# A change to a kernel

A Trainium2 kernel in raw Bass. Each change is traced through the code before it is run; then its result is given, and at the end why.

## The inputs

From the reference program:

~~~python
kernel_name = 'mk_prb_d1_jaxref_r4_0e6463'
~~~

The reference program's inputs, by name, type and shape:

~~~text
L0_attn_x: float32 [4, 2048, 256]
L0_attn_Wq: float32 [256, 256]
L0_attn_Wk: float32 [256, 256]
L0_attn_Wv: float32 [256, 256]
L0_attn_Wo: float32 [256, 256]
L0_ffn_w_gate: float32 [704, 256]
L0_ffn_w_up: float32 [704, 256]
L0_ffn_w_down: float32 [256, 704]
~~~

## The kernel

This version passes the check below. Parts that the changes do not touch are left out, as marked.

~~~python
from contextlib import ExitStack
import numpy as np
import concourse.bass as bass
from concourse import mybir
from concourse.bass import ds
ALU = mybir.AluOpType
ACT = mybir.ActivationFunctionType
F32 = mybir.dt.float32
I32 = mybir.dt.int32
BF16 = mybir.dt.bfloat16
AX = mybir.AxisListType
P = 128
BATCH, SEQ, DIM, HEADS, INNER = 4, 2048, 256, 16, 704
HEAD = DIM // HEADS
KT = DIM // P
GROUP = 512
GT = GROUP // P
TILES = BATCH * SEQ // P
GROUPS = BATCH * SEQ // GROUP
HG = 4
HGS = HEADS // HG
GU = 2 * INNER
IT = -(-INNER // P)
FP4_BLOCK = 16
FP4_DOWN = 1.0 - 2.0 ** -21
LN_EPS = 1e-5
MASK = -3.0e38
# ... lines 28 to 30 left out
ROWS_M = ROWS + PARTS
VW = 2 * HEAD
QB = SEQ // GROUP
# ... lines 34 to 44 left out
        self.eng, self.sem, self.base, self.n = eng, sem, 0, 0
    def enter(self, base):
        self.base, self.n = base, 0
    def __call__(self, ins):
        self.n += 1
        ins.then_inc(self.sem, 1)
        self.eng.wait_ge(self.sem, self.base + self.n)
def loop(nc, eng, count):
    return nc.Fori(0, count, engines=[eng.engine], hint_back_edge=True)
# ... lines 54 to 75 stand in the diff
    blocks = src.rearrange("p (n b) -> p n b", b=FP4_BLOCK)
    link(nc.vector.tensor_reduce(amax, blocks, AX.X, ALU.max, apply_absolute_value=True))
    link(nc.vector.tensor_scalar(nscale, amax, -1.0 / 6.0, -1e-12, ALU.mult, ALU.min))
    link(nc.vector.reciprocal(inv, nscale))
    return nc.vector.scalar_tensor_tensor(out=scaled.rearrange("p (n b) -> p n b", b=FP4_BLOCK), in0=blocks,
                                          scalar=-FP4_DOWN, in1=inv.unsqueeze(2).broadcast_to(shape),
                                          op0=ALU.mult, op1=ALU.mult)
def fp4_rounded(nc, link, scaled, magic, nscale, out):
    shape = [out.shape[0], out.shape[1] // FP4_BLOCK, FP4_BLOCK]
    link(nc.vector.scalar_tensor_tensor(out=scaled, in0=magic, scalar=1.25 * MAGIC, in1=scaled,
                                        op0=ALU.max, op1=ALU.add))
    link(nc.vector.scalar_tensor_tensor(out=scaled, in0=magic, scalar=1.25 * MAGIC, in1=scaled,
                                        op0=ALU.max, op1=ALU.subtract))
    return nc.vector.tensor_tensor(out.rearrange("p (n b) -> p n b", b=FP4_BLOCK),
                                   scaled.rearrange("p (n b) -> p n b", b=FP4_BLOCK),
                                   nscale.unsqueeze(2).broadcast_to(shape), ALU.mult)
FP4_LINKS = 5
def norm_ffn_qkv(nc, d, x_all, woT, identf):
    with ExitStack() as ctx:
        def sb(name, shape, dtype=F32):
            return ctx.enter_context(nc.sbuf_tensor(name, shape, dtype))
        def sem(name):
            return ctx.enter_context(nc.semaphore(name))
        gu = ctx.enter_context(nc.psum_tensor("gu", [P, 2, 3 * 512], F32))
        misc = ctx.enter_context(nc.psum_tensor("misc", [P, 2, 512], F32))
        wqkvT = sb("wqkvT_sb", [P, KT, 3 * DIM])
        wguT = sb("wguT", [P, KT, GU])
        wdT = sb("wdT", [P, IT, DIM])
# ... lines 104 to 110 left out
        xq = sb("xq", [P, GT, DIM])
        xT = sb("xT", [P, 2 * KT, GROUP])
        silu = sb("silu", [P, 2, INNER])
        hid = sb("hid", [P, INNER])
        hq = sb("hq", [P, 2, IT * P])
        hT = sb("hT", [P, 2, IT, P])
        amax = sb("amax", [P, 6 * DIM // FP4_BLOCK])
        scale = sb("scale", [P, 6 * DIM // FP4_BLOCK])
        inv = sb("inv", [P, 6 * DIM // FP4_BLOCK])
        nscale = sb("nscale", [P, 2, INNER // FP4_BLOCK])
        scaled = sb("scaled", [P, 2, INNER])
        magic = sb("magic", [P, 2, INNER])
        raw = sb("raw", [P, 4, GROUP])
        turned = sb("turned", [P, 4, GROUP])
        cs = sb("cs", [P, 2, GROUP])
        parts = sb("parts", [P, PARTS, 4, GROUP], BF16)
        vt = sb("vt", [P, HGS, GT, HG, VW])
        wd_raw = sb("wd_raw", [P, KT, INNER])
        wgu_raw = parts[:].rearrange("p a b c -> p (a b c)").bitcast(F32)[:, 0:GU // P * DIM].rearrange(
# ... lines 130 to 141 stand in the diff
        xn_ready = sem("xn_ready")
        scaled_ready = sem("scaled_ready")
        magic_ready = sem("magic_ready")
        xq_ready = sem("xq_ready")
        bank_full = [sem("bank_full0"), sem("bank_full1")]
        bank_free = [sem("bank_free0"), sem("bank_free1")]
        gu_full = sem("gu_full")
        gu_free = sem("gu_free")
        silu_ready = sem("silu_ready")
        hq_ready = sem("hq_ready")
        turned_ready = sem("turned_ready")
        cs_loaded = sem("cs_loaded")
        rope_ready = sem("rope_ready")
        part1_ready = sem("part1_ready")
        rest_ready = sem("rest_ready")
        part2_ready = sem("part2_ready")
        part3_ready = sem("part3_ready")
        parts_stored = sem("parts_stored")
        v_stored = sem("v_stored")
# ... lines 161 to 171 stand in the diff
            step = [("gu", 0, 0), ("v", 1, 0), ("gu", 1, 0), ("gu", 2, 0), *turned_hidden(0), ("gu", 3, 0), ("v", 2, 0),
                    ("down", 0, 0), ("v", 3, 0), *turned_hidden(1), ("h0", 2, 0), ("x", 0, 1), ("h1", 2, 0), ("x", 1, 1),
                    ("down", 1, 0), ("qk", 0, 1), ("qk", 1, 1), ("qk", 2, 1), ("down", 2, 0), ("h0", 3, 0),
                    ("xq", 0, 1), ("h1", 3, 0), ("qk", 3, 1), ("v", 0, 1), ("down", 3, 0), ("xq", 1, 1)]
            return [job for job in step if more or not job[2]]
        def numbered(step):
            return {job: n for n, job in enumerate(job for job in step if job[0] != "gu")}
        LEAD = len(lead)
        job_no = {None: numbered(lead), True: numbered(jobs(True)), False: numbered(jobs(False))}
        BANK_JOBS = len(job_no[True]) // 2
        assert len(job_no[True]) % 2 == 0
        def bank_use(g, more, job):
            n = job_no[more][job]
# ... lines 185 to 191 stand in the diff
        def wait_taken(eng, g, more, job):
            bank, uses = bank_use(g, more, job)
            eng.wait_ge(bank_free[bank], uses + 2)
        def wait_last_taken(eng, g, more, jobs):
            last = {job_no[more][job] % 2: job for job in sorted(jobs, key=lambda job: job_no[more][job])}
            for job in last.values():
                wait_taken(eng, g, more, job)
        @block.sync
        def _(sp):
            xr = d["x"].rearrange("(t p) k -> p t k", p=P)
            wr = d["w_gu"].rearrange("(r p) k -> p r k", p=P)
            sp.dma_start(x_all[:, 0:GT, :], xr[:, 0:GT, :]).then_inc(x_first, 16)
# ... lines 204 to 214 stand in the diff
            def store_part(g, p):
                for f in range(4):
                    first = HEAD // 2 * (f % 2)
                    place = (PARTS - 1 - p if f // 2 else p) * HEAD + first
                    dst = d["qkp"][f // 2, :, ds(g, 1), place:place + HEAD // 2].rearrange(
                        "h g e a c -> h (g e a) c")
                    sp.dma_start(dst, parts[:, p, f, :]).then_inc(parts_stored, 16)
            def group(g, more):
                if more:
                    await_on(sp, sp_passed, turned_ready, g + 2)
                    angles(g + 1)
                await_on(sp, sp_passed, part1_ready, g + 1)
                store_part(g, 0)
                for t in range(1, GT):
                    wait_taken(sp, g, more, ("v", t, 0))
                    sp.sem_inc(sp_passed, 1)
                sp.dma_start(d["vscr"][:, ds(g, 1)].rearrange("h g p c -> p (h g) c"),
                             vt[:].rearrange("p h t a b -> p h (t a b)")).then_inc(v_stored, 16)
                await_on(sp, sp_passed, part2_ready, g + 1)
                store_part(g, 1)
# ... lines 235 to 266 stand in the diff
                    if t >= HALF:
                        wait_taken(pe, g - 1, True, ("xq", 1, 1))
                    pe.wait_ge(gu_free, group * GT + t + 1)
                    for c0 in range(0, GU, 512):
                        w = min(512, GU - c0)
                        for k in range(KT):
                            mm = nc.tensor.matmul(gu[:, t % 2, c0:c0 + w], xT[:, KT + k, t * P:(t + 1) * P],
                                                  wguT[:, k, c0:c0 + w], start=(k == 0), stop=(k == KT - 1))
                    mm.then_inc(gu_full, 1)
                    return
                b, uses = bank_use(g, more, (kind, t, ahead))
                bank = misc[:, b, :]
                if kind == "x":
# ... lines 280 to 285 stand in the diff
                    pe.wait_ge(hq_ready, group * GT + t + 1)
                elif kind == "down":
                    wait_last_taken(pe, g, more, turned_hidden(t))
                pe.wait_ge(bank_free[b], uses + 1)
                if kind in ("x", "xq"):
                    for c in range(KT * HALF):
                        src = (xn if kind == "x" else xq)[:, t * HALF + c % HALF, (c // HALF) * P:(c // HALF + 1) * P]
                        mm = nc.tensor.transpose(bank[:, c * P:(c + 1) * P], src, identf[:])
                elif kind == "qk":
                    for k in range(KT):
                        mm = nc.tensor.matmul(bank, wqkvT[:, k, t * P:(t + 1) * P], xT[:, k, :],
                                              start=(k == 0), stop=(k == KT - 1))
                elif kind == "v":
# ... lines 299 to 304 stand in the diff
                                                 hq[:, t % 2, i * P:(i + 1) * P], identf[:])
                else:
                    for i in range(IT):
# ... lines 308 to 315 stand in the diff
                    job(g, True, kind, t, ahead)
            for kind, t, ahead in jobs(False):
                job(GROUPS - 1, False, kind, t, ahead)
        @block.scalar
        def _(act):
            def norm(g, t):
                nc.scalar.activation(xn[:, t, :], x_all[:, ds(g * GT + t, 1), :].rearrange("p a b -> p (a b)"),
                                     ACT.Identity, scale=rstd[:, ds(g * GT + t, 1)],
                                     bias=nmr[:, ds(g * GT + t, 1)]).then_inc(xn_ready, 1)
# ... lines 325 to 345 stand in the diff
                wait_full(act, g, more, (kind, t, ahead))
                if kind in ("x", "xq"):
                    k0 = 0 if kind == "x" else KT
                    dst = xT[:, k0:k0 + KT, t * HALF * P:(t + 1) * HALF * P]
                    src = bank.rearrange("p (k c) -> p k c", c=HALF * P)
                elif kind == "qk":
                    if t == 0:
                        act.wait_ge(rest_ready, group + 1)
                    dst, src = raw[:, t, :], bank
                elif kind == "v":
                    if t == 0:
# ... lines 357 to 362 stand in the diff
                    dst = hT[:, t % 2, 4:IT, :]
                    src = bank[:, 0:(IT - 4) * P].rearrange("p (k c) -> p k c", c=P)
                nc.scalar.copy(dst, src).then_inc(bank_free[bank_use(g, more, (kind, t, ahead))[0]], 1)
            def magnitude(n, par, w):
                act.wait_ge(scaled_ready, n + 1)
                nc.scalar.activation(magic[:, par, 0:w], scaled[:, par, 0:w], ACT.Abs, scale=MAGIC).then_inc(magic_ready, 1)
            def group(g, more):
                def taken(kind, *tiles, ahead=0):
                    for t in tiles:
                        if more or not ahead:
                            take(g, more, kind, t, ahead)
                def norms(*tiles):
# ... lines 375 to 377 left out
                def gate(t):
                    act.wait_ge(gu_full, g * GT + t + 1)
                    nc.scalar.activation(silu[:, t % 2, :], gu[:, t % 2, 0:INNER], ACT.Silu).then_inc(silu_ready, 1)
# ... lines 381 to 399 left out
                nc.scalar.copy(parts[:, 0, :, :], raw[:]).then_inc(part1_ready, 1)
# ... lines 401 to 413 left out
                taken("qk", 0, 1, ahead=1)
                act.wait_ge(rest_ready, g + 2)
                nc.scalar.copy(parts[:, 1, :, :], turned[:]).then_inc(part2_ready, 1)
                taken("qk", 2, ahead=1)
                taken("h0", 3)
                taken("xq", 0, ahead=1)
                taken("h1", 3)
                magnitude_x(1)
# ... lines 422 to 431 stand in the diff
            group(GROUPS - 1, False)
        @block.gpsimd
        def _(pool):
            nc.gpsimd.memset(vt[:], 1.0).then_inc(pads_set, 1)
            for s, n in ((bank_free[0], 1), (bank_free[1], 1), (gu_free, 2), (turned_ready, 1), (rope_ready, 1),
                         (rest_ready, 1), (part3_ready, 1), (parts_stored, 1), (v_stored, 1)):
                pool.sem_inc(s, n)
# ... lines 439 to 457 stand in the diff
                nc.vector.tensor_tensor(sd, even[:, :, 1], odd[:, :, 1], ALU.subtract)
                link(nc.vector.tensor_tensor(v, even[:, :, 2], odd[:, :, 2], ALU.add))
                nc.vector.tensor_scalar(m, m, 0.5, None, ALU.mult)
                nc.vector.tensor_scalar(v, v, 1.0 / DIM, LN_EPS, ALU.mult, ALU.add)
                link(nc.vector.scalar_tensor_tensor(out=sd, in0=sd, scalar=0.25, in1=sd, op0=ALU.mult, op1=ALU.mult))
                nc.vector.tensor_tensor(v, v, sd, ALU.add).then_inc(var_ready, 1)
            def reciprocals(tiles, done):
                m, sd, v, r, n = (a[:, tiles.start:tiles.stop] for a in (mean, std, var, rstd, nmr))
                dve.wait_ge(std_ready, done)
                link(nc.vector.reciprocal(r, sd))
                link(nc.vector.tensor_tensor(n, r, r, ALU.mult))
                link(nc.vector.tensor_tensor(n, n, v, ALU.mult))
                link(nc.vector.tensor_scalar(n, n, -0.5, 1.5, ALU.mult, ALU.add))
# ... lines 471 to 485 stand in the diff
                fp4_scaled(nc, link, src, amax[:, 0:b], nscale[:, par, 0:b], inv[:, 0:b],
                           scaled[:, par, 0:w]).then_inc(scaled_ready, 1)
            def rounded_to(n, par, out):
                w = out.shape[1]
                dve.wait_ge(magic_ready, n + 1)
                return fp4_rounded(nc, link, scaled[:, par, 0:w], magic[:, par, 0:w],
                                   nscale[:, par, 0:w // FP4_BLOCK], out)
            def halves_of(a, half):
                return a[:, half * HALF:(half + 1) * HALF, :].rearrange("p t k -> p (t k)")
            def scale_x(g, n, half):
                dve.wait_ge(xn_ready, g * GT + HALF * (half + 1))
                scaled_to(n, half, halves_of(xn, half))
            def round_x(n, half, before=None):
                if before is not None and not half:
                    wait_full(dve, before - 1, True, ("xq", 1, 1))
                rounded_to(n, half, halves_of(xq, half)).then_inc(xq_ready, 1)
            LOW, HIGH = slice(0, 4, 2), slice(1, 4, 2)
            def spread(c, n):
                return cs[:, c, :].unsqueeze(1).broadcast_to([P, n, GROUP])
            def rope_products(g, more):
                before, ahead = (None, 0) if more is None else (g - 1, 1)
                wait_last_taken(dve, before, more, [("qk", f, ahead) for f in range(4)])
# ... lines 508 to 511 left out
                nc.vector.tensor_tensor(raw[:], raw[:], spread(0, 4), ALU.mult).then_inc(turned_ready, 1)
            def rope_sums(g):
                dve.wait_ge(turned_ready, g + 2)
                nc.vector.tensor_tensor(raw[:, LOW, :], raw[:, LOW, :], turned[:, LOW, :], ALU.subtract)
                nc.vector.tensor_tensor(raw[:, HIGH, :], raw[:, HIGH, :], turned[:, HIGH, :],
                                        ALU.add).then_inc(rope_ready, 1)
            def second_rest(g):
                dve.wait_ge(part1_ready, g + 1)
                nc.vector.tensor_tensor(turned[:], raw[:], parts[:, 0, :, :], ALU.subtract).then_inc(rest_ready, 1)
            def third_part(g):
                dve.wait_ge(part2_ready, g + 1)
                nc.vector.tensor_tensor(parts[:, 2, :, :], turned[:], parts[:, 1, :, :],
                                        ALU.subtract).then_inc(part3_ready, 1)
            def scale_h(g, t):
# ... lines 526 to 528 left out
                nc.vector.tensor_tensor(hid[:], silu[:, t % 2, :], gu[:, t % 2, INNER:GU], ALU.mult).then_inc(gu_free, 1)
                dve.wait_ge(gu_free, g * GT + t + 3)
                scaled_to(n, t % 2, hid[:])
            def round_h(g, more, t):
                if t >= 2:
                    wait_full(dve, g, more, ("h1", t - 2, 0))
                rounded_to(g * QUANTISED + HALVES + t, t % 2, hq[:, t % 2, 0:INNER]).then_inc(hq_ready, 1)
            def add_down(g, more, t):
                b, _ = bank_use(g, more, ("down", t, 0))
# ... lines 538 to 550 stand in the diff
            def group(g, more):
                link.enter(g * per_group + first)
                ahead = g * QUANTISED + HALVES + GT
                rope_sums(g)
                scale_h(g, 0)
                round_h(g, more, 0)
                scale_h(g, 1)
                scale_h(g, 2)
                round_h(g, more, 1)
# ... lines 560 to 580 left out
def attention_plan():
    tiles, n = [], 0
# ... lines 583 to 610 left out
    plan, rows, outs, scored, at = [], [], 0, 0, 0
# ... lines 612 to 641 left out
def load_sums(sp, d, dst, b, loaded):
    for qb in range(QB):
        src = d["oscr"][:, b * QB + qb].rearrange("h (k r) c -> h k r c", r=VW)[:, :, HEAD, :]
        sp.dma_start(dst[qb * HEADS:(qb + 1) * HEADS, :], src).then_inc(loaded, 16)
# ... lines 646 to 649 left out
def load_turned(eng, d, dst, g, k, loaded):
    for h in range(HGS // KT):
        src = d["oscr"][k * HGS // KT + h, g].rearrange("(k r) c -> k r c", r=VW)[:, 0:HEAD, :]
        rows = slice(h * HG * HEAD, (h + 1) * HG * HEAD)
        eng.dma_start(dst[rows, k, :], src).then_inc(loaded, 16)
# ... lines 655 to 658 left out
def split_recips(pool, nc, links, base, rest, parts):
    nc.gpsimd.tensor_copy(parts[0], rest).then_inc(links, 1)
    pool.wait_ge(links, base + 1)
    nc.gpsimd.tensor_tensor(rest, rest, parts[0], ALU.subtract).then_inc(links, 1)
# ... lines 663 to 666 left out
def attention(nc, d, identf, qs0, ks0, ahead, sums, pickb, recips):
    plan, STEPS = attention_plan()
    HEAD_STEPS = HG * STEPS
    SCORE_SLOTS, TILE_SLOTS, PROB_STEPS = 3, 4, 2 * WEIGH_STEPS
# ... lines 671 to 685 left out
    with ExitStack() as ctx:
        def sb(name, shape, dtype=F32):
            return ctx.enter_context(nc.sbuf_tensor(name, shape, dtype))
        def sem(name):
            return ctx.enter_context(nc.semaphore(name))
        score = ctx.enter_context(nc.psum_tensor("score", [P, SCORE_SLOTS, GROUP], F32))
        acc = ctx.enter_context(nc.psum_tensor("acc", [P, GROUP], F32))
# ... lines 693 to 712 left out
        q_loaded = [[sem(f"q_loaded{i}_{c}") for c in range(QB)] for i in range(2)]
        k_loaded = [[sem(f"k_loaded{i}_{c}") for c in range(QB)] for i in range(2)]
# ... lines 715 to 736 left out
        sp_passed = sem("sp_passed2")
        block = ctx.enter_context(nc.Block())
        @block.sync
        def _(sp):
            def stack(buf, which, it, c, loaded):
                src = d["qkp"][which].rearrange("h g e a c -> (h g) e a c")[ds(it * QB + c, 1)].rearrange(
                    "a e h c -> (a e) h c")
                row = 0
                for parts in range(PARTS, 0, -1):
                    first = (PARTS - parts) * HEAD if which else 0
                    sp.dma_start(buf[row:row + parts * HEAD, :, c * GROUP:(c + 1) * GROUP],
                                 src[first:first + parts * HEAD]).then_inc(loaded, 16)
                    row += parts * HEAD
            def v_load(par, it):
                src = d["vscr"].rearrange("h g p c -> (h g) p c")[ds(it * QB, QB)]
                sp.dma_start(vs[par][:].rearrange("p g t h e -> p g (t h e)"),
                             src.rearrange("g p c -> p g c")).then_inc(v_loaded[par], 16)
# ... lines 754 to 759 left out
            def store(it, e):
                qb = e[1]
                await_on(sp, sp_passed, acc_taken, it * QB + qb + 2)
                dst = d["oscr"].rearrange("h g p c -> (h g) p c")[ds(it * QB + qb, 1)]
                sp.dma_start(dst.rearrange("a p c -> (a p) c"), acc_sb[:, qb % 2, :]).then_inc(out_stored[qb % 2], 16)
            def place_row(it, par, more, e):
                n, _ = place(it, more, e)
                await_on(sp, sp_passed, tile_taken, n + 1 + TILE_SLOTS)
# ... lines 768 to 777 left out
            def iteration(it, par, more):
                last = QB - 1
                for e in plan:
                    if e[0] == "row" and (more or not e[-1]):
                        place_row(it, (par + e[-1]) % 2, more, e)
                    elif e[0] == "out":
                        store(it, e)
                        if more is False and e[1] == 1:
                            for stored in out_stored:
                                await_on(sp, sp_passed, stored, it * (QB // 2 * 16) + 1)
                            await_on(sp, sp_passed, scores_ready, it * HEAD_STEPS)
# ... lines 789 to 793 left out
                    elif e[0] == "scores" and e[1] % HG == HG - 1 and more is True:
                        n, qb, kb = e[2:5]
                        if n == last_step[qb]:
                            await_on(sp, sp_passed, scores_ready, it * HEAD_STEPS + HG * (n + 1))
                            stack(qs[par], 0, it + 2, qb, q_loaded[par][qb])
                        if qb == last and kb % GT == GT - 1:
                            await_on(sp, sp_passed, scores_ready, it * HEAD_STEPS + HG * (n + 1))
                            stack(ks[par], 1, it + 2, kb // GT, k_loaded[par][kb // GT])
                if more is True:
                    await_on(sp, sp_passed, pv_done, it * STEPS + STEPS + PROB_STEPS)
# ... lines 804 to 809 left out
            await_on(sp, sp_passed, pick_ready, 1)
            await_on(sp, sp_passed, recips_split, 1)
            for p in range(PARTS):
                sp.dma_start(batch_recips(d, p, slice(0, BATCH - 1)), sum_parts[:, p, :, :]).then_inc(recips_stored, 16)
            await_on(sp, sp_passed, recips_stored, PARTS * 16)
            for b in range(BATCH - 2):
                load_recips(sp, d, recips[:, b * QB:(b + 1) * QB, :], b, recips_loaded)
            await_on(sp, sp_passed, ahead_loaded, len(ahead) * HGS * 16)
            await_on(sp, sp_passed, recips_loaded, (BATCH - 2) * PARTS * 16)
            await_on(sp, sp_passed, out_stored[0], ITERS * QB // 2 * 16 + 1)
            await_on(sp, sp_passed, out_stored[1], ITERS * QB // 2 * 16 + 1)
        @block.tensor
        def _(pe):
# ... lines 823 to 826 left out
            def max_tile(it, more, i, par, e):
                _, n, qb, j, c, h0, heads, width, _ = e
# ... lines 829 to 831 left out
                bank = tile_slot(it, more, e)
                q0, k0 = (GT * qb + j) * P, c * GROUP
                for h in range(heads):
                    mm = nc.tensor.matmul(bank[:, h * width:(h + 1) * width],
                                          qs[par][0:ROWS, h0 + h, q0:q0 + P], ks[par][0:ROWS, h0 + h, k0:k0 + width],
                                          start=(h == 0), stop=True, skip_group_check=True)
                mm.then_inc(tile_full, 1)
            def max_row(it, more, at, e):
                if it is None:
                    pe.wait_ge(identb_ready, 2)
                pe.wait_ge(top_ready, at * QB + e[1] + 1)
                bank = tile_slot(it, more, e)
                nc.tensor.matmul(bank[:, 0:P], top_parts[:, e[1], :], identb[:],
                                 start=True, stop=True).then_inc(tile_full, 1)
            def scores(it, par, e):
                _, k, n, qb, kb, j = e
# ... lines 848 to 853 left out
                bank = score[:, k % SCORE_SLOTS, :]
                mm = nc.tensor.matmul(bank[:, 0:width], ks[par][0:ROWS_M, h, kb * P:(kb + 1) * P],
                                      qs[par][0:ROWS_M, h, qb * GROUP + off:(qb + 1) * GROUP],
                                      start=True, stop=True)
                if j is not None:
                    mm = nc.tensor.matmul(bank[:, 0:P], maskb[:], identb[:], start=False, stop=True,
                                          skip_group_check=True)
                mm.then_inc(scores_ready, 1)
            def weigh(it, i, par, e):
                _, n, qb, kb, j = e
# ... lines 864 to 869 left out
                for h in range(HG):
                    mm = nc.tensor.matmul(acc[h * VW:(h + 1) * VW, off:GROUP], vs[par][:, kb // GT, kb % GT, h, :],
                                          prob[:, (HG * n + h) % PROB_SLOTS, 0:GROUP - off],
                                          start=(kb == 0), stop=True, skip_group_check=True)
                mm.then_inc(pv_done, 1)
# ... lines 875 to 897 left out
        def _(act):
            act.dma_start(mask[:], d["mask"]).then_inc(mask_loaded, 16)
            act.dma_start(pick[:], d["spread"]).then_inc(pick_loaded, 16)
            nc.scalar.copy(identb[:], identf[:]).then_inc(identb_ready, 1)
            act.wait_ge(mask_loaded, 16)
            nc.scalar.copy(maskb[:], mask[:, GROUP - P:GROUP]).then_inc(maskb_ready, 1)
            act.wait_ge(pick_loaded, 16)
            nc.scalar.copy(pickb[:], pick[:]).then_inc(pick_ready, 1)
            def exponentials(it, e):
                _, k, n, qb, kb, j = e
# ... lines 908 to 911 left out
                nc.scalar.activation(prob[:, k % PROB_SLOTS, 0:width], score[:, k % SCORE_SLOTS, 0:width],
                                     ACT.Exp, scale=HEAD ** -0.5).then_inc(probs_ready, 1)
            def take_acc(it, e):
# ... lines 915 to 917 left out
                nc.scalar.copy(acc_sb[:, qb % 2, :], acc[:]).then_inc(acc_taken, 1)
# ... lines 919 to 927 left out
        def _(pool):
# ... lines 929 to 935 left out
            TOP_LINKS = 3
            def split_maxima(number, qb):
                part = top_parts[:, qb, 0:ROW_COLS].rearrange("q (h p j) -> q j h p", p=PARTS, j=GT)
                m, r = (a[:].rearrange("p (j h) -> p j h", h=HG) for a in (topm, rest))
                done = number * TOP_LINKS
                await_on(pool, pool_passed, topm_ready, number + 1)
                nc.gpsimd.tensor_copy(part[:, :, :, 0], m).then_inc(pool_links, 1)
                await_on(pool, pool_passed, pool_links, done + 1)
                nc.gpsimd.tensor_tensor(r, m, part[:, :, :, 0], ALU.subtract).then_inc(pool_links, 1)
                await_on(pool, pool_passed, pool_links, done + 2)
                nc.gpsimd.tensor_copy(part[:, :, :, 1], r).then_inc(pool_links, 1)
                await_on(pool, pool_passed, pool_links, done + 3)
# ... lines 948 to 962 left out
        def _(dve):
# ... lines 964 to 969 left out
            def reduce_tile(it, more, e):
                _, _, qb, j, c, h0, heads, width, _ = e
                bank = tile_bank(it, more, e)
# ... lines 973 to 976 left out
                for h in range(heads):
                    head = bank[:, h * width:(h + 1) * width]
                    last = nc.vector.tensor_tensor_reduce(
                        out=head, in0=head, in1=mask[:, GROUP - width:GROUP],
                        scale=1.0, scalar=MASK, op0=ALU.add, op1=ALU.max, accum_out=top[:, j, h0 + h, c:c + 1])
                last.then_inc(tile_taken, 1)
            def maxima(it, more, number, qb):
                n, _ = place(it, more, last_tile[qb])
# ... lines 985 to 1014 left out
def out_projection(nc, d, x_all, woT, ahead, pickb, recips, out):
    FIRST = len(ahead)
    Y_SLOTS = 4
    with ExitStack() as ctx:
        def sb(name, shape, dtype=F32):
            return ctx.enter_context(nc.sbuf_tensor(name, shape, dtype))
        def sem(name):
            return ctx.enter_context(nc.semaphore(name))
        spread = ctx.enter_context(nc.psum_tensor("o_spread", [P, 2, KT, GROUP], F32))
        prod = ctx.enter_context(nc.psum_tensor("o_prod", [P, GT, 512], F32))
# ... lines 1025 to 1045 left out
        def _(sp):
            rows = out.rearrange("(g t p) k -> g p t k", t=GT, p=P)
# ... lines 1048 to 1063 left out
        def _(act):
# ... lines 1065 to 1068 left out
        def _(pe):
# ... lines 1070 to 1078 left out
            def project(g, t):
# ... lines 1080 to 1082 left out
                for k in range(KT):
                    mm = nc.tensor.matmul(prod[:, t, 0:DIM], scaledT[g % 2][:, k, t * P:(t + 1) * P], woT[:, k, :],
# ... lines 1085 to 1093 left out
        def _(pool):
# ... lines 1095 to 1098 left out
        def _(dve):
            def scale(g):
# ... lines 1101 to 1121 left out
def program(nc, d, out):
    d["qkp"] = nc.dram_tensor("qkp", [2, HGS, GROUPS, PARTS * HEAD, HG, GROUP], BF16).ap()
    d["vscr"] = nc.dram_tensor("vscr", [HGS, GROUPS, P, GT * HG * VW], F32).ap()
    d["oscr"] = nc.dram_tensor("oscr", [HGS, GROUPS, P, GROUP], F32).ap()
    d["rscr"] = nc.dram_tensor("rscr", [PARTS, BATCH, QB, HEADS, GROUP], BF16).ap()
    with nc.sbuf_tensor("x_all", [P, TILES, DIM], F32) as x_all, nc.sbuf_tensor("woT_sb", [P, KT, DIM], F32) as woT, \
            nc.sbuf_tensor("identf_sb", [P, P], F32) as identf:
        norm_ffn_qkv(nc, d, x_all, woT, identf)
        with nc.sbuf_tensor("qs0", [P, HG, SEQ], BF16) as qs0, nc.sbuf_tensor("ks0", [P, HG, SEQ], BF16) as ks0, \
                nc.sbuf_tensor("pickb", [PARTS * HEADS, DIM], BF16) as pickb, \
                nc.sbuf_tensor("recips", [PARTS * HEADS, SPLIT, GROUP], BF16) as recips:
# ... lines 1133 to 1138 left out
def constants():
# ... lines 1140 to 1149 left out
    spread = (part_head[:, None] == head_of[None, :]).astype(np.float32)
    return {"spread": spread, "cos": np.tile(cos, (1, BATCH)), "sin": np.tile(sin, (1, BATCH)).astype(np.float32), "mask": mask,
# ... lines 1152 to 1174 left out
~~~

## The check

Each version is built for the chip and then run in the instruction-level simulator with its race detector on. The run must end, and the outputs must be finite and agree with the reference within bounds. A version can fail by a data race, a semaphore race, a deadlock, NaN or inf, wrong values, a read of memory that it has not written, or a refusal by the build. The simulator fills memory that was never written with NaN and refuses most reads of bytes that still belong to an earlier tile. The race detector takes semaphore waits and drains, with what follows from them, as order. Queue order serves between TensorE's matmuls and transposes, except in the row-tile case below; on another engine it does not order a compute instruction's write after an earlier compute instruction's read, whatever the distance. It also counts as data races, when nothing orders them, two engines on one PSUM bank and 32-partition quadrant, reads included; two matmuls from different row tiles of one tiling mode into one bank and quadrant; and two Pool instructions in which different Q7 cores both read or both write the same 16 partitions, the cores being counted from each operand's start partition. A wait on an engine's compute instruction covers its earlier compute instructions. Most reads of SBUF or PSUM bytes last written under another tensor's name are refused, padding included.

## Change 1, to the kernel above

~~~diff
--- before.py
+++ after.py
@@ -54,22 +54,6 @@
 def await_on(sp, passed, sem, value):
     sp.wait_ge(sem, value)
     sp.sem_inc(passed, 1)
-def fp4(nc, link, src, out, amax, scale, inv, scaled, magic):
-    shape = [src.shape[0], src.shape[1] // FP4_BLOCK, FP4_BLOCK]
-    def blocks(ap):
-        return ap.rearrange("p (n b) -> p n b", b=FP4_BLOCK)
-    def spread(ap):
-        return ap.unsqueeze(2).broadcast_to(shape)
-    link(nc.vector.tensor_reduce(amax, blocks(src), AX.X, ALU.max, apply_absolute_value=True))
-    nc.vector.tensor_scalar(scale, amax, 1.0 / 6.0, 1e-12, ALU.mult, ALU.max)
-    link(nc.vector.tensor_scalar(inv, amax, 1.0 / (6.0 * FP4_DOWN), 1e-12 / FP4_DOWN, ALU.mult, ALU.max))
-    link(nc.vector.reciprocal(inv, inv))
-    link(nc.vector.tensor_tensor(blocks(scaled), blocks(src), spread(inv), ALU.mult))
-    link(nc.vector.tensor_scalar(magic.bitcast(I32), scaled.bitcast(I32), 0x7FFFFFFF, None, ALU.bitwise_and))
-    link(nc.vector.tensor_scalar(magic, magic, 1.25, 2.0 ** 22, ALU.max, ALU.mult))
-    link(nc.vector.tensor_tensor(scaled, scaled, magic, ALU.add))
-    link(nc.vector.tensor_tensor(scaled, scaled, magic, ALU.subtract))
-    return nc.vector.tensor_tensor(blocks(out), blocks(scaled), spread(scale), ALU.mult)
 MAGIC = 2.0 ** 22
 def fp4_scaled(nc, link, src, amax, nscale, inv, scaled):
     shape = [src.shape[0], src.shape[1] // FP4_BLOCK, FP4_BLOCK]
@@ -130,12 +114,15 @@
             "p (r k) -> p r k", k=DIM)
         x_first = sem("x_first")
         gu_loaded = [sem("gu_loaded0"), sem("gu_loaded1")]
+        qkv_loaded = sem("qkv_loaded")
         w_loaded = sem("w_loaded")
+        w_scaled = sem("w_scaled")
+        w_magic = sem("w_magic")
         x_loaded = sem("x_loaded")
         dve_chain = sem("dve_chain")
         w_quantised = sem("w_quantised")
         w_turned = sem("w_turned")
-        w_taken = [sem("w_taken0"), sem("w_taken1")]
+        w_taken = sem("w_taken")
         var_ready = sem("var_ready")
         std_ready = sem("std_ready")
         ln_ready = sem("ln_ready")
@@ -161,11 +148,12 @@
         pads_set = sem("pads_set")
         sp_passed = sem("sp_passed1")
         block = ctx.enter_context(nc.Block())
-        GU_ROWS = slice(0, 6), slice(6, GU // P)
+        GU_ROWS = slice(0, 5), slice(5, GU // P)
         HALF, HALVES = GT // 2, 2
         QUANTISED = GT + HALVES
         ahead = [("x", 0), ("x", 1)] + [("qk", f) for f in range(4)]
-        lead = [(*job, 0) for job in ahead] + [("v", 0, 0), ("xq", 0, 0), ("xq", 1, 0)]
+        lead = [(*job, 0) for job in ahead] + [("v", 0, 0), ("xq", 0, 0), ("xq", 1, 0)] + [("wd", i, 0) for i in (0, 2, 4, 5)]
+        BEFORE_XQ = lead.index(("xq", 0, 0))
         def turned_hidden(t):
             return [("h0", t, 0), ("h1", t, 0)]
         def jobs(more):
@@ -185,7 +173,13 @@
             if more is None:
                 return n % 2, n // 2
             return (LEAD + n) % 2, g * BANK_JOBS + (LEAD + n) // 2
-        w_jobs = [("gu", k, r) for k in range(KT) for r in (0, 4, 8)] + [("down", i, 0) for i in (0, 2, 4, 5)]
+        def down_blocks(i):
+            return (i, i + 1) if i < 4 else (i,)
+        flat = [a.rearrange("p a b -> p (a b)") for a in (silu[:], turned[:], nscale[:], wdT[:])]
+        gate_rows = [wgu_raw[:, rows, :].rearrange("p r k -> p (r k)") for rows in GU_ROWS]
+        hT_flat = hT[:].rearrange("p a b c -> p (a b c)")
+        weights = [(gate_rows[0], flat[0], hT_flat, flat[2]), (gate_rows[1], flat[1], flat[3], scale[:]),
+                   (wd_raw[:].rearrange("p k i -> p (k i)"), flat[0], hT_flat, flat[2])]
         def wait_full(eng, g, more, job):
             bank, uses = bank_use(g, more, job)
             eng.wait_ge(bank_full[bank], uses + 1)
@@ -204,11 +198,6 @@
             for n, rows in enumerate(GU_ROWS):
                 sp.dma_start(wgu_raw[:, rows, :], wr[:, rows, :]).then_inc(gu_loaded[n], 16)
             sp.dma_start(wd_raw[:], d["w_down"].rearrange("(r p) k -> p r k", p=P)).then_inc(w_loaded, 16)
-            sp.dma_start(identf[:], d["identf"]).then_inc(w_loaded, 16)
-            sp.dma_start(wqkvT[:], d["wqkvT"].rearrange("(t p) n -> p t n", p=P)).then_inc(w_loaded, 16)
-            sp.dma_start(woT[:], d["woT"].rearrange("(t p) n -> p t n", p=P)).then_inc(w_loaded, 16)
-            for g in range(1, GROUPS):
-                sp.dma_start(x_all[:, g * GT:(g + 1) * GT, :], xr[:, g * GT:(g + 1) * GT, :]).then_inc(x_loaded, 16)
             def angles(g):
                 sp.dma_start(cs[:, 0, :], d["cos"][:, ds(g * GROUP, GROUP)]).then_inc(cs_loaded, 16)
                 sp.dma_start(cs[:, 1, :], d["sin"][:, ds(g * GROUP, GROUP)]).then_inc(cs_loaded, 16)
@@ -235,32 +224,21 @@
                 await_on(sp, sp_passed, part3_ready, g + 2)
                 store_part(g, 2)
             angles(0)
+            for g in range(1, GROUPS):
+                sp.dma_start(x_all[:, g * GT:(g + 1) * GT, :], xr[:, g * GT:(g + 1) * GT, :]).then_inc(x_loaded, 16)
+            sp.dma_start(woT[:], d["woT"].rearrange("(t p) n -> p t n", p=P)).then_inc(w_loaded, 16)
             with sp.Fori(0, GROUPS - 1) as g:
                 group(g, True)
             group(GROUPS - 1, False)
             await_on(sp, sp_passed, parts_stored, GROUPS * PARTS * 4 * 16 + 1)
             await_on(sp, sp_passed, v_stored, GROUPS * 16 + 1)
+            await_on(sp, sp_passed, w_loaded, 2 * 16)
         @block.tensor
         def _(pe):
-            pe.wait_ge(w_loaded, 4 * 16)
-            for n, (kind, a, r0) in enumerate(w_jobs):
-                if n >= 2:
-                    pe.wait_ge(w_taken[n % 2], n // 2)
-                pe.wait_ge(w_quantised, 2 if kind == "gu" else 3)
-                if kind == "gu":
-                    for r in range(r0, min(r0 + 4, GU // P)):
-                        mm = nc.tensor.transpose(misc[:, n % 2, (r - r0) * P:(r - r0 + 1) * P],
-                                                 wgu_raw[:, r, a * P:(a + 1) * P], identf[:])
-                else:
-                    for i in ((a, a + 1) if a < 4 else (a,)):
-                        w = min(P, INNER - i * P)
-                        for k in range(KT):
-                            c = (i - a) * DIM + k * P
-                            mm = nc.tensor.transpose(misc[0:w, n % 2, c:c + P], wd_raw[:, k, i * P:i * P + w], identf[:])
+            def turn_gate(k):
+                for r in range(GU // P):
+                    mm = nc.tensor.transpose(gu[:, k, r * P:(r + 1) * P], wgu_raw[:, r, k * P:(k + 1) * P], identf[:])
                 mm.then_inc(w_turned, 1)
-            pe.wait_ge(w_taken[0], len(w_jobs) // 2)
-            pe.wait_ge(w_taken[1], len(w_jobs) // 2)
-            pe.wait_ge(pads_set, 2)
             def job(g, more, kind, t, ahead):
                 group = ahead if g is None else g + ahead
                 if kind == "gu":
@@ -280,6 +258,8 @@
                     pe.wait_ge(xn_ready, group * GT + HALF * (t + 1))
                 elif kind == "xq":
                     pe.wait_ge(xq_ready, group * 2 + t + 1)
+                elif kind == "wd":
+                    pe.wait_ge(w_quantised, 3)
                 elif kind == "qk" and t == 0:
                     wait_last_taken(pe, g, more, [("x", 0, ahead), ("x", 1, ahead)])
                 elif kind == "h0":
@@ -299,6 +279,12 @@
                     for k in range(KT):
                         mm = nc.tensor.matmul(bank[:, 0:DIM], xT[:, k, t * P:(t + 1) * P],
                                               wqkvT[:, k, 2 * DIM:3 * DIM], start=(k == 0), stop=(k == KT - 1))
+                elif kind == "wd":
+                    for i in down_blocks(t):
+                        w = min(P, INNER - i * P)
+                        for k in range(KT):
+                            c = (i - t) * DIM + k * P
+                            mm = nc.tensor.transpose(bank[0:w, c:c + P], wd_raw[:, k, i * P:i * P + w], identf[:])
                 elif kind in ("h0", "h1"):
                     for i in range(4) if kind == "h0" else range(4, IT):
                         mm = nc.tensor.transpose(bank[:, (i % 4) * P:(i % 4 + 1) * P],
@@ -308,8 +294,16 @@
                         mm = nc.tensor.matmul(bank[:, 0:DIM], hT[:, t % 2, i, :], wdT[:, i, :],
                                               start=(i == 0), stop=(i == IT - 1))
                 mm.then_inc(bank_full[b], 1)
-            for kind, t, ahead in lead:
+            pe.wait_ge(qkv_loaded, 2 * 16)
+            for kind, t, ahead in lead[:BEFORE_XQ]:
                 job(None, None, kind, t, ahead)
+            pe.wait_ge(w_quantised, 2)
+            for k in range(KT):
+                turn_gate(k)
+            for kind, t, ahead in lead[BEFORE_XQ:]:
+                job(None, None, kind, t, ahead)
+            pe.wait_ge(w_taken, KT)
+            pe.wait_ge(pads_set, 3)
             wait_taken(pe, None, None, ("xq", 0, 0))
             with pe.Fori(0, GROUPS - 1) as g:
                 for kind, t, ahead in jobs(True):
@@ -325,21 +319,20 @@
             def deviation(tiles, done):
                 act.wait_ge(var_ready, done)
                 nc.scalar.activation(std[:, tiles], var[:, tiles], ACT.Sqrt).then_inc(std_ready, 1)
+            act.dma_start(identf[:], d["identf"]).then_inc(qkv_loaded, 16)
+            act.dma_start(wqkvT[:], d["wqkvT"].rearrange("(t p) n -> p t n", p=P)).then_inc(qkv_loaded, 16)
             deviation(slice(0, GT), 1)
             act.wait_ge(ln_ready, 1)
             for t in range(GT):
                 norm(0, t)
-            for n, (kind, a, r0) in enumerate(w_jobs):
-                act.wait_ge(w_turned, n + 1)
-                if kind == "gu":
-                    w = min(4, GU // P - r0) * P
-                    nc.scalar.copy(wguT[:, a, r0 * P:r0 * P + w], misc[:, n % 2, 0:w]).then_inc(w_taken[n % 2], 1)
-                elif a < 4:
-                    nc.scalar.copy(wdT[:, a:a + 2, :], misc[:, n % 2, :].rearrange("p (a b) -> p a b", a=2)
-                                   ).then_inc(w_taken[n % 2], 1)
-                else:
-                    w = min(P, INNER - a * P)
-                    nc.scalar.copy(wdT[0:w, a, :], misc[0:w, n % 2, 0:DIM]).then_inc(w_taken[n % 2], 1)
+            def weight_magnitude(n):
+                piece, room, magic_room, _ = weights[n]
+                w = piece.shape[1]
+                act.wait_ge(w_scaled, n + 1)
+                nc.scalar.activation(magic_room[:, 0:w], room[:, 0:w], ACT.Abs, scale=MAGIC).then_inc(w_magic, 1)
+            def take_gate(k):
+                act.wait_ge(w_turned, k + 1)
+                nc.scalar.copy(wguT[:, k, :], gu[:, k, 0:GU]).then_inc(w_taken, 1)
             def take(g, more, kind, t, ahead):
                 group = ahead if g is None else g + ahead
                 bank = misc[:, bank_use(g, more, (kind, t, ahead))[0], :]
@@ -357,6 +350,11 @@
                         act.wait_ge(v_stored, group * 16 + 1)
                     dst = vt[:, :, t, :, 0:HEAD]
                     src = bank[:, 0:DIM].rearrange("p (g h e) -> p g h e", g=HGS, h=HG)
+                elif kind == "wd":
+                    w = min(P, INNER - t * P)
+                    n = len(down_blocks(t))
+                    dst = wdT[0:w, t:t + n, :]
+                    src = bank[0:w, 0:n * DIM].rearrange("p (a b) -> p a b", a=n)
                 elif kind == "h0":
                     dst, src = hT[:, t % 2, 0:4, :], bank.rearrange("p (k c) -> p k c", c=P)
                 else:
@@ -422,10 +420,21 @@
                 taken("qk", 3, ahead=1)
                 taken("v", 0, ahead=1)
                 taken("xq", 1, ahead=1)
-            for kind, t, ahead in lead:
-                if kind == "xq":
-                    magnitude(t, t, HALF * DIM)
-                take(None, None, kind, t, ahead)
+            def lead_taken(*jobs):
+                for kind, t in jobs:
+                    take(None, None, kind, t, 0)
+            lead_taken(("x", 0), ("x", 1))
+            weight_magnitude(0)
+            lead_taken(("qk", 0), ("qk", 1))
+            weight_magnitude(1)
+            lead_taken(("qk", 2), ("qk", 3), ("v", 0))
+            magnitude(0, 0, HALF * DIM)
+            take_gate(0)
+            magnitude(1, 1, HALF * DIM)
+            take_gate(1)
+            lead_taken(("xq", 0), ("xq", 1))
+            weight_magnitude(2)
+            lead_taken(("wd", 0), ("wd", 2), ("wd", 4), ("wd", 5))
             deviation(slice(GT, TILES), 2)
             with act.Fori(0, GROUPS - 1) as g:
                 group(g, True)
@@ -439,19 +448,25 @@
         @block.vector
         def _(dve):
             link = Chain(dve, dve_chain)
-            nc.vector.memset(wdT[64:P, IT - 1, :], 0.0)
             nc.vector.memset(hq[:, :, INNER:IT * P], 0.0).then_inc(pads_set, 1)
-            def quantise_w(piece, done):
+            def scale_w(n):
+                piece, room, _, scales = weights[n]
                 w = piece.shape[1]
                 b = w // FP4_BLOCK
-                room = [a.rearrange("p a b -> p (a b)")[:, 0:w] for a in (raw, turned)]
-                fp4(nc, link, piece, piece, amax[:, 0:b], scale[:, 0:b], inv[:, 0:b], *room).then_inc(w_quantised, 1)
-                dve.wait_ge(w_quantised, done)
-            def variances(tiles):
-                at = slice(tiles.start, tiles.stop)
+                fp4_scaled(nc, link, piece, amax[:, 0:b], scales[:, 0:b], inv[:, 0:b], room[:, 0:w]).then_inc(w_scaled, 1)
+            def round_w(n):
+                piece, room, magic_room, scales = weights[n]
+                w = piece.shape[1]
+                dve.wait_ge(w_magic, n + 1)
+                fp4_rounded(nc, link, room[:, 0:w], magic_room[:, 0:w], scales[:, 0:w // FP4_BLOCK], piece
+                            ).then_inc(w_quantised, 1)
+                dve.wait_ge(w_quantised, n + 1)
+            def statistics(tiles):
                 for t in tiles:
                     last = nc.vector.bn_stats(stats[:, t, :], x_all[:, t, :])
                 link(last)
+            def variances(tiles):
+                at = slice(tiles.start, tiles.stop)
                 even, odd = stats[:, at, 0:3], stats[:, at, 3:6]
                 m, sd, v, r, n = (a[:, at] for a in (mean, std, var, rstd, nmr))
                 nc.vector.tensor_tensor(m, even[:, :, 1], odd[:, :, 1], ALU.add)
@@ -471,15 +486,6 @@
                 link(nc.vector.tensor_tensor(r, r, n, ALU.mult))
                 nc.vector.scalar_tensor_tensor(out=n, in0=m, scalar=-1.0, in1=r, op0=ALU.mult,
                                                op1=ALU.mult).then_inc(ln_ready, 1)
-            dve.wait_ge(x_first, 16)
-            variances(range(0, GT))
-            dve.wait_ge(gu_loaded[0], 16)
-            quantise_w(wgu_raw[:, GU_ROWS[0], :].rearrange("p r k -> p (r k)"), 1)
-            reciprocals(range(0, GT), 1)
-            dve.wait_ge(gu_loaded[1], 16)
-            quantise_w(wgu_raw[:, GU_ROWS[1], :].rearrange("p r k -> p (r k)"), 2)
-            dve.wait_ge(w_loaded, 4 * 16)
-            quantise_w(wd_raw[:].rearrange("p k i -> p (k i)"), 3)
             def scaled_to(n, par, src):
                 w = src.shape[1]
                 b = w // FP4_BLOCK
@@ -538,13 +544,30 @@
                 wait_full(dve, g, more, ("down", t, 0))
                 xt = x_all[:, ds(g * GT + t, 1), :].rearrange("p a b -> p (a b)")
                 nc.vector.tensor_tensor(xt, misc[:, b, 0:DIM], xt, ALU.add).then_inc(bank_free[b], 1)
+            dve.wait_ge(x_first, 16)
+            statistics(range(0, GT))
+            variances(range(0, GT))
+            reciprocals(range(0, GT), 1)
+            for n in range(2):
+                dve.wait_ge(gu_loaded[n], 16)
+                scale_w(n)
+                dve.wait_ge(w_scaled, n + 1)
+            for n in range(2):
+                round_w(n)
+            nc.vector.memset(wdT[64:P, IT - 1, :], 0.0).then_inc(pads_set, 1)
             scale_x(0, 0, 0)
             scale_x(0, 1, 1)
             round_x(0, 0)
             round_x(1, 1)
+            dve.wait_ge(w_loaded, 16)
+            dve.wait_ge(xq_ready, 2)
+            scale_w(2)
+            dve.wait_ge(x_loaded, (GROUPS - 1) * 16)
+            statistics(range(GT, 3 * GT))
+            round_w(2)
+            statistics(range(3 * GT, TILES))
+            variances(range(GT, TILES))
             rope_products(0, None)
-            dve.wait_ge(x_loaded, (GROUPS - 1) * 16)
-            variances(range(GT, TILES))
             reciprocals(range(GT, TILES), 2)
             first = link.n
             per_group = FP4_LINKS * (GT + 2) + 1
~~~

### Trace

1. Inventory in diff order.
- `fp4` goes.
- New semaphores `qkv_loaded`, `w_scaled`, `w_magic`; `w_taken` becomes one semaphore.
- `GU_ROWS` becomes 5 and 6 rows. `lead` gains four `wd` jobs, and `BEFORE_XQ` is added.
- `w_jobs` gives way to `weights`, which borrows `silu`, `turned`, `nscale`, `wdT`, `hT`, `scale`.
- SP: `identf` and `wqkvT` loads leave; the `x_all` loads and `woT` move after `angles(0)`; a last wait on `w_loaded` is added.
- PE: `turn_gate` into `gu`, `wd` jobs into `misc`, and a wait on `pads_set` 3.
- ACT: two DMAs, `weight_magnitude`, `take_gate`, a new lead order.
- DVE: `scale_w`, `round_w`, `statistics`, a moved `wdT` memset, a new prologue order.

2. Shapes of the borrowed rooms.
- Piece 0 is 5*256 = 1280 wide. `silu` flat is 1408, `hT` flat 2*6*128 = 1536, and `nscale` flat 88 against 80 blocks.
- Piece 1 is 6*256 = 1536. `turned` is 2048, `wdT` flat 6*256 = 1536, `scale` 96 against 96 blocks.
- Piece 2 is 2*704 = 1408. `silu` is 1408, `hT` 1536, `nscale` 88 against 88.
`amax` and `inv` have 96. All fit, and every read slice has the width its writer used.

3. Do reused rooms collide on DVE? `scale_w(0)` and `scale_w(1)` share `amax` and `inv`; `dve.wait_ge(w_scaled, n + 1)` separates them. `round_w` ends in `dve.wait_ge(w_quantised, n + 1)`, so the read of `wdT` as magic room is over before the memset of `wdT[64:P, IT - 1, :]`, and the read of `nscale` is over before `scale_x(0, 0, 0)`. `scale_w(2)` rewrites `nscale` after `dve.wait_ge(xq_ready, 2)`, which covers both `round_x` calls. Closed.

4. Across ACT: `weight_magnitude(2)` writes `hT` after `w_scaled` 3, which DVE raises after `round_w(0)` read it. `gate` later writes `silu`; the `wd` takes before it need `bank_full`, whose PE job waits for `w_quantised` 3, after DVE's last read of `silu`. The same path orders ACT's `wdT` writes after the magic read. `parts`, which holds `wgu_raw`, is rewritten by ACT only after `take_gate(1)` waits `w_turned` 2. Closed.

5. PSUM. `gu` has six banks, and `turn_gate(k)` uses the three of `gu[:, k]`, 1408 of 1536 columns. Eleven 128-column transposes each stay in one bank. ACT copies after `w_turned` k+1 while PE may write the other three banks. The loop's `gu` matmuls follow `pe.wait_ge(w_taken, KT)`. A `wd` job fills at most 512 columns of `misc`; for t = 5 it writes 64 partitions, and ACT reads `bank[0:w]` with w = 64. No unwritten read.

6. Bank numbering. `lead` has 6+3+4 = 13 jobs: seven on bank 0, six on bank 1. The first loop job is number 13, bank 1, uses 6, and the next is bank 0, uses 7; both match. A full step has 24 jobs besides `gu`, so `BANK_JOBS` = 12. For g = 0 and t >= 2, `wait_taken(pe, g - 1, True, ("xq", 1, 1))` gives n = 23, bank 0, uses -12+18 = 6, threshold 8. That is the take of `wd` 5 (index 12). ACT issued the `xq` take earlier, and a wait on its later instruction covers it. A middle trip adds 12 uses per bank and stays consistent; the last starts at 13 + 15*24.

7. Can the prologue deadlock? DVE raises `var_ready` 1, ACT raises `std_ready`, DVE finishes `reciprocals`, ACT norms four tiles. PE runs x, qk and v; ACT takes x, then waits `w_scaled` 1, which needs only DVE and `gu_loaded`. `round_w(0)` needs `w_magic` 1, `round_w(1)` needs `w_magic` 2, and ACT reaches that after taking qk 0 and 1. PE then meets `w_quantised` 2. ACT's `magnitude(0, ...)` needs `scale_x`, after `round_w(1)`. `take_gate` needs PE, which is free. The `xq` takes need `xq_ready`, which `round_x` raises. `weight_magnitude(2)` follows and frees `round_w(2)`, then `wd`; `deviation` needs `var_ready` 2 from DVE. No cycle.

8. Pads and identity: `pads_set` has three increments (Pool `vt`, DVE `hq`, DVE `wdT`), and PE waits for 3, the total. `qkv_loaded` gets 16+16, and PE waits for 32, also the total, before its first transpose.

9. `w_loaded`: who increments it now? SP issues `wd_raw` with `.then_inc(w_loaded, 16)`, then `angles(0)`, fifteen `x_all` loads, then `woT` with `.then_inc(w_loaded, 16)`. Total 32. DVE has `dve.wait_ge(w_loaded, 16)` before `scale_w(2)`. Before the change it waited `4 * 16`, the total of four.
Does anything order `woT` after `wd_raw` landed? Between them SP executes only `dma_start` calls: no `wait_ge`, no `await_on`. `woT` does not depend on DVE either. The Trainium skill's DMA page says completion is not FIFO per issuing engine, and that two DMAs in flight sharing one semaphore can fill each other's count, so one per in-flight slot is needed. Thus `w_loaded` >= 16 can be met by increments of `woT`, in whole or part, with `wd_raw` still landing.

10. Could another wait on DVE close it? Earlier ones are on `x_first`, `std_ready`, `gu_loaded`, `w_scaled`, `w_magic`, `w_quantised`, `xn_ready`, `magic_ready`, `xq_ready` and the chain; none comes from `wd_raw`. `dve.wait_ge(x_loaded, ...)` comes after `scale_w(2)` and covers other DMAs. The final `await_on(sp, sp_passed, w_loaded, 2 * 16)` only closes the block. `gu_loaded` is kept as two semaphores for just this situation. The wait stays ambiguous.

11. Other split waits: `x_loaded` and the initial `cs_loaded` loads carry no new partial threshold in the printed lines. `w_quantised`, `w_scaled` and `w_magic` are each raised by a single engine in sequence.

12. Weighing: arithmetic, rooms, banks and progress hold. The one fault is structural on every schedule: a threshold of 16 on a semaphore that two unordered DMAs raise to 32. With `woT` queued behind the x loads the values would probably still come out right in a timed run, but the detector should report the wait as one that different increments can meet. The unordered read of `wd_raw` is the same fault seen as data. Forecast: semaphore race.

Verdict before the run: it fails with a semaphore race (chance of passing: 10 in 100).

### Result

The version failed with a data race.

~~~text
RaceCondition: Single-core race (core 0)
WRITE(vt) without proper synchronization with prior op WRITE(vt) which is Pool instruction #5, but this WRITE is only synchronized with Pool instructions through #4.
Prior Instruction I-923 :  PL Memset out=[dt.float32@vt_set:[[2048, 128], [1, 2048]]] mode=Const constant=1065353216  update:S[pads_set]++1
Current Instruction I-654 : ACT TensorCopy wait:S[v_stored]>=1 out=[dt.float32@vt_set:[[2048, 128], [512, 4], [32, 4], [1, 16]]] in=[dt.float32@misc_set:[[1024, 128], [1, 256]]]  update:S[bank_free0]++1
~~~

## Trying a fix

The message sets two writes of `vt` against each other: Pool instruction #5, the `memset` to 1.0 that raises `pads_set`, and ACT's copy for lead job ("v", 0), which waits for `v_stored` >= 1. Pool's `sem_inc` supplies that 1, but it does not await the memset; ACT is synchronized only through Pool #4. Before, PE waited for `pads_set` 2 ahead of every job, so `bank_full` carried the order. The change moved that wait behind the lead. ACT needs the total, 3, before the v take; DVE's third increment needs only `w_magic` 2, already raised. Waiting there leaves PE's new order intact. A second wait also lacks order: `w_loaded` 16 can be met by the `woT` load instead of `wd_raw`, since nothing separates the two DMAs. `woT` needs its own semaphore.

~~~diff
--- before.py
+++ after.py
@@ -117,4 +117,5 @@
         qkv_loaded = sem("qkv_loaded")
         w_loaded = sem("w_loaded")
+        wo_loaded = sem("wo_loaded")
         w_scaled = sem("w_scaled")
         w_magic = sem("w_magic")
@@ -227,5 +228,5 @@
             for g in range(1, GROUPS):
                 sp.dma_start(x_all[:, g * GT:(g + 1) * GT, :], xr[:, g * GT:(g + 1) * GT, :]).then_inc(x_loaded, 16)
-            sp.dma_start(woT[:], d["woT"].rearrange("(t p) n -> p t n", p=P)).then_inc(w_loaded, 16)
+            sp.dma_start(woT[:], d["woT"].rearrange("(t p) n -> p t n", p=P)).then_inc(wo_loaded, 16)
             with sp.Fori(0, GROUPS - 1) as g:
                 group(g, True)
@@ -233,5 +234,5 @@
             await_on(sp, sp_passed, parts_stored, GROUPS * PARTS * 4 * 16 + 1)
             await_on(sp, sp_passed, v_stored, GROUPS * 16 + 1)
-            await_on(sp, sp_passed, w_loaded, 2 * 16)
+            await_on(sp, sp_passed, wo_loaded, 16)
         @block.tensor
         def _(pe):
@@ -428,5 +429,7 @@
             lead_taken(("qk", 0), ("qk", 1))
             weight_magnitude(1)
-            lead_taken(("qk", 2), ("qk", 3), ("v", 0))
+            lead_taken(("qk", 2), ("qk", 3))
+            act.wait_ge(pads_set, 3)
+            lead_taken(("v", 0))
             magnitude(0, 0, HALF * DIM)
             take_gate(0)
~~~

ACT's first write of `vt` now follows all three `pads_set` increments, and later v takes follow it. No cycle arises: DVE reaches its `wdT` memset with two magnitudes that ACT has already issued. `w_loaded` and `wo_loaded` each have one DMA, waited for at 16, so neither wait is ambiguous. One semaphore is added. The remaining risk is a fault in the reordered prologue that the first report hid. Chance of passing: 82 in 100.

The patched version passed the check.

The run confirms that the two writes of `vt` are ordered and that no other fault is reported; it was not made on a chip. The `wo_loaded` hunks were not tested alone. The patch cures the race but adds more order than needed: ACT's v take now also awaits DVE's `hq` and `wdT` memsets, so it cannot overlap `round_w(0)` and `round_w(1)`. A semaphore raised by Pool's memset alone would avoid that.

## Why change 1 failed

The Trainium skill's PSUM page gives the rule: a sequencer increment waits only for the dispatch of earlier instructions, not for their completion. Before the change, ACT's copies came behind PE's early wait through `bank_full`. On a chip, nothing in the failing version orders the two writes either: a late memset could replace v values with 1.0. This was not run on a chip.

The trace in hindsight. Step 8 stopped too early. Its counts are right: it added the three increments of `pads_set` and matched `pe.wait_ge(pads_set, 3)`. It did not ask which instructions run before that wait. In the diff that wait stands after `for kind, t, ahead in lead[BEFORE_XQ:]:`, while `("v", 0, 0)` lies in `lead[:BEFORE_XQ]`. No step listed the waits that the removed PE lines had carried. Step 12's "The one fault" is therefore false.

Steps 9 and 10 found a different weakness, the shared count of `wd_raw` and `woT`. The skill's DMA page supports that concern. The message does not report it, and no run tested it alone, so whether the checker would flag it is open. The patched version does not have it.

To carry over. When a wait moves later on one engine, list every job now issued before it and check what still orders those jobs, on the engines they feed, after the awaited write. A semaphore raised by a sequencer instruction behind that write does not show that the write has completed, unless a wait for the write or a drain on that engine comes first.
